# A change to a kernel

A Trainium2 kernel in raw Bass. Each change is traced through the code before it is run; then its result is given, and at the end why.

## The inputs

From the reference program:

~~~python
kernel_name = 'mk_macaron_d1_jaxref_r8_8a7b65'
~~~

The reference program's inputs, by name, type and shape:

~~~text
L0_attn_x: float32 [8, 512, 128]
L0_attn_miu_x: float32 [1, 1, 128]
L0_attn_lambda_: float32 [5, 1, 1, 128]
L0_attn_A_lora: float32 [128, 160]
L0_attn_B_lora: float32 [5, 32, 128]
L0_attn_td_miu: float32 [1, 1, 128]
L0_attn_td_A: float32 [128, 64]
L0_attn_td_B: float32 [64, 128]
L0_attn_u: float32 [2, 64]
L0_attn_Wr: float32 [128, 128]
L0_attn_Wk: float32 [128, 128]
L0_attn_Wv: float32 [128, 128]
L0_attn_Wg: float32 [128, 128]
L0_attn_Wo: float32 [128, 128]
L0_attn_gn_gamma: float32 [128]
L0_attn_gn_beta: float32 [128]
L0_ffn_ln1_w: float32 [128]
L0_ffn_ln1_b: float32 [128]
L0_ffn_w_qkv: float32 [128, 384]
L0_ffn_w_proj: float32 [128, 128]
L0_ffn_ln2_w: float32 [128]
L0_ffn_ln2_b: float32 [128]
L0_ffn_gate_w: float32 [128, 8]
L0_ffn_gate_b: float32 [8]
L0_ffn_w1: float32 [8, 128, 512]
L0_ffn_w2: float32 [8, 512, 128]
~~~

## The kernel

This version passes the check below. Parts that the changes do not touch are left out, as marked.

~~~python
from contextlib import ExitStack
import concourse.bass as bass
from concourse import mybir
F32 = mybir.dt.float32
BF16 = mybir.dt.bfloat16
I32 = mybir.dt.int32
ALU = mybir.AluOpType
ACT = mybir.ActivationFunctionType
AX_X = mybir.AxisListType.X
ds = bass.ds
P = 128
B, T = 8, 512
TOK = B * T
NT = TOK // P
TPB = T // P
# ... lines 16 to 21 stand in the diff
HALF = 64
MAXROW = HALF - SPLITS
STACK = HALF
VW = 32
E, HID = 8, 512
HC = HID // P
SLOTS = TOK // P + E
EPS = 1e-5
RING = 4
SL = 8
ST = NT // SL
SW = ST * P
LATE = 24
def own(nc, name):
    return f"{name}_{nc.next_id()}"
class Phase(ExitStack):
    def __init__(self, nc):
        super().__init__()
        self.nc, self.semaphores = nc, []
    def semaphore(self, name):
        self.semaphores.append(self.nc.alloc_semaphore(own(self.nc, name)))
        return self.semaphores[-1]
    def __exit__(self, *failure):
        if failure[0] is None:
            self.nc.clear_and_free_semaphores(self.semaphores)
# ... lines 47 to 49 left out
    for sem, value in waits:
        eng.wait_ge(sem, value)
    eng.sem_inc(passed, 1)
def pipeline(eng, count, stages, step, unroll=2):
    peeled = -(-(stages + stages % 2 + 2) // unroll) * unroll
    for j in range(peeled):
        step(j, j % unroll, lambda k, j=j: j >= k)
    with eng.Fori(peeled // unroll, count // unroll) as turn:
        for i in range(unroll):
            step(unroll * turn + i, i, lambda k: True)
    for j in range(count, count + stages):
        step(j, j % unroll, lambda k, j=j: j - k < count)
def after(eng, sem, j, back=0, per=1):
    if not isinstance(j, int) or j - back >= 0:
        eng.wait_ge(sem, (j - back + 1) * per)
def after_same_parity(eng, sem, j, i, back=0, per=16):
    if not isinstance(j, int) or j - back >= 0:
        eng.wait_ge(sem, (j - back - i) * (per // 2) + per)
class LayerNorm:
    def __init__(self, nc, ctx, name, tiles, eps, width=P, bufs=1):
        self.nc, self.tiles, self.eps, self.width, self.bufs = nc, tiles, eps, width, bufs
        def sb(what, shape, dt=F32):
            return ctx.enter_context(nc.sbuf_tensor(own(nc, f"{name}_{what}"), shape, dt))
        self.total, self.mean = sb("total", [P, tiles]), sb("mean", [P, tiles])
        self.square_sum, self.power = sb("square_sum", [P, tiles]), sb("power", [P, tiles])
        self.square = sb("square", [P, tiles, width])
        self.var, self.rstd = sb("var", [P, bufs, tiles]), sb("rstd", [P, bufs, tiles])
        self.centered = [sb(f"centered{i}", [P, tiles, width]) for i in range(bufs)]
        def sem(what):
            return ctx.semaphore(f"{name}_{what}")
        self.passed = sem("passed")
        self.mean_step, self.sum_step, self.pool_step = sem("mean_step"), sem("sum_step"), sem("pool_step")
        self.is_centered, self.is_squared = sem("is_centered"), sem("is_squared")
        self.var_ready, self.done = sem("var_ready"), sem("done")
# ... lines 84 to 128 left out
def load_constants(nc, ctx, d, x_all, padding, xs):
    s = {}
    def sb(name, shape, dt=F32):
        s[name] = ctx.enter_context(nc.sbuf_tensor(own(nc, name), shape, dt))
        return s[name]
    def column(name):
        return d["L0_ffn_" + name].rearrange("(c a) -> c a", a=1)
    first = [(sb("ident", [P, P]), d["ident"]), (sb("w_qkv", [P, 3 * P]), d["w_qkv"]),
# ... lines 137 to 161 left out
    loaded, rest_loaded = ctx.semaphore("constants_loaded"), ctx.semaphore("rest_loaded")
    s["padding"] = padding
    s["x_loaded"] = [ctx.semaphore("x_loaded0"), ctx.semaphore("x_loaded1")]
    cast = ctx.semaphore("ident_cast")
    zeros_set, zeroed = ctx.semaphore("zeros_set"), ctx.semaphore("zeroed")
    x_slices = slices_of(d["L0_attn_x"])
    def load_rest(sp):
        with sp.Fori(1, SL // 2) as pair:
            for i in range(2):
                sp.wait_ge(s["x_loaded"][i], 16 * pair)
                here = ds((2 * pair + i) * ST, ST)
                sp.dma_start(x_all[:, here, :], x_slices[:, here, :]).then_inc(s["x_loaded"][i], 16)
    def load_late(sp, part):
# ... lines 175 to 182 left out
        elif part <= E + 4:
            f = part - E - 1
            at = slice(f * LORA, (f + 1) * LORA)
            sp.dma_start(s["B_lora"][at, f, :], d[a + "B_lora"][f]).then_inc(rest_loaded, 16)
# ... lines 187 to 189 left out
    with nc.Block() as block:
        @block.sync
        def _(sp):
            for dst, src in first:
                sp.dma_start(dst[:], src).then_inc(loaded, 16)
            for i in range(2):
                here = slice(i * ST, (i + 1) * ST)
                sp.dma_start(x_all[:, here, :], x_slices[:, here, :]).then_inc(s["x_loaded"][i], 16)
            sp.wait_ge(loaded, 16 * len(first))
            sp.wait_ge(zeros_set, 3)
        @block.vector
        def _(vec):
            vec.wait_ge(loaded, 16 * len(first))
            nc.vector.memset(s["ones"][:], 1.0).then_inc(cast, 1)
            vec.wait_ge(cast, 1)
        @block.gpsimd
        def _(pool):
            nc.gpsimd.memset(s["B_lora"][:], 0.0).then_inc(zeros_set, 1)
# ... lines 208 to 214 stand in the diff
        sems = []
        def sem(name):
            x = ctx.semaphore(name)
            sems.append(x)
            return x
        def sbs(name, shape, dt=F32):
            return [sb(f"{name}{i}", shape, dt) for i in range(2)]
        def sem(name):
            return ctx.semaphore(name)
        stats, moments = sb("stats", [P, ST, 6]), sbs("moments", [P, ST, 2])
        spread, scales, power = sbs("spread", [P, 2, ST]), sbs("scales", [P, 2, ST]), sb("power", [P, 2, ST])
        stats_made, moments_made, spread_made, scales_made, normed = (
            sem("stats_made"), sem("moments_made"), sem("spread_made"), sem("scales_made"), sem("normed"))
        power_set = sem("power_set")
        zn, hT = sbs("zn", [P, ST, P]), sbs("hT", [P, SW])
        parts = {k: sbs(k + "_parts", [P, SPLITS, SW], F32R) for k in "qk"}
        ones_set, turned, h_ready = sem("ones_set"), sem("turned"), sem("h_ready")
        made = {k: sem(k + "_made") for k in "qkv"}
# ... lines 233 to 238 stand in the diff
            def _(sp):
                def step(j, i, present):
                    o = 1 - i
                    if present(3):
                        for k, dram in (("q", qd), ("k", kd)):
# ... lines 244 to 249 stand in the diff
                for k in "qk":
                    for i in range(2):
                        sp.wait_ge(stored[k][i], 16 * SL // 2)
            @block.vector
            def _(vec):
                v = nc.vector
                def moments_of(j, i):
                    after(vec, moments_made, j, 1)
                    for q in range(ST):
                        v.bn_stats(stats[:, q, :], x_all[:, j * ST + q, :] if isinstance(j, int)
                                   else x_all[:, ds(j * ST + q, 1), :].rearrange("p a c -> p (a c)")).then_inc(stats_made, 1)
# ... lines 261 to 266 left out
                    after(vec, scales_made, j, 2)
# ... lines 268 to 270 left out
                def norm(j, i):
                    vec.wait_ge(scales_made, j + 1)
                    after(vec, turned, j, 2)
                    for q in range(ST):
                        x = x_all[:, ds(j * ST + q, 1), :].rearrange("p a c -> p (a c)")
                        z = z_all[:, ds(j * ST + q, 1), :].rearrange("p a c -> p (a c)")
# ... lines 277 to 281 left out
                def step(j, i, present):
                    o = 1 - i
                    if present(0):
                        if load is not None:
                            after_same_parity(vec, s["x_loaded"][i], j, i)
                        moments_of(j, i)
                    if present(1):
                        norm(j - 1, o)
                    if present(3):
                        for k in "qk":
                            after(vec, high[k], j, 3)
                            v.tensor_tensor(parts[k][o][:, 1, :], psX[k][o], parts[k][o][:, 0, :].bitcast(F32),
                                            ALU.subtract).then_inc(low[k], 1)
                pipeline(vec, SL, 3, step)
            @block.scalar
            def _(act):
                a = nc.scalar
                def step(j, i, present):
                    o = 1 - i
                    if present(3):
                        for k in "qk":
                            after(act, made[k], j, 3)
                            after_same_parity(act, stored[k][o], j - 3, o, 2)
                            a.activation(parts[k][o][:, 0, :], psX[k][o], ACT.Copy).then_inc(high[k], 1)
                    if present(2):
                        after(act, turned, j, 2)
                        after(act, made["v"], j, 4)
                        a.activation(hT[i][:], psT[i], ACT.Identity, bias=s["ln1_b"][:, 0:1],
                                     scale=s["ln1_w"][:, 0:1]).then_inc(h_ready, 1)
                    if present(3):
                        after(act, made["v"], j, 3)
                        if isinstance(j, int) and j == 3:
                            act.wait_ge(ones_set, 1)
                        a.activation(v_all[:, ds((j - 3) * ST, ST), :, 0:DK],
                                     psV[o].rearrange("p (t h d) -> p t h d", h=H, d=DK), ACT.Copy).then_inc(v_kept, 1)
                pipeline(act, SL, 3, step)
            @block.gpsimd
            def _(pool):
                g = nc.gpsimd
                def step(j, i, present):
                    if present(0):
# ... lines 323 to 332 stand in the diff
                def step(j, i, present):
                    o = 1 - i
                    if present(3):
                        after(pe, h_ready, j, 3)
                        for m, k in enumerate("qk"):
                            after(pe, low[k], j, 5)
                            t.matmul(psX[k][o], s["w_qkv"][:, m * P:(m + 1) * P], hT[o][:],
                                     start=True, stop=True).then_inc(made[k], 1)
                        after(pe, v_kept, j, 5)
                        for q in range(ST):
                            last = t.matmul(psV[o][:, q * P:(q + 1) * P], hT[o][:, q * P:(q + 1) * P],
                                            s["w_qkv"][:, 2 * P:], start=True, stop=True)
                        last.then_inc(made["v"], 1)
                    if present(2):
                        after(pe, normed, j, 2)
                        for q in range(ST):
# ... lines 349 to 364 stand in the diff
        neg_wide = sb("neg_wide", [P, P], F32R)
        neg_parts = neg_wide[:, 0:NMAX].rearrange("p (e a m) -> p e a m", e=2, a=SPLITS)
        max_rows = [sb(f"max_rows{i}", [P, P], F32R) for i in range(2)]
# ... lines 368 to 375 stand in the diff
        e_ready, e_read = sem("e_ready"), sem("e_read")
        pv_unit = sem("pv_unit")
        split_step, split_done, rows_turned, rows_kept, rows_placed = (
            sem("split_step"), sem("split_done"), sem("rows_turned"), sem("rows_kept"), sem("rows_placed"))
# ... lines 380 to 382 left out
        RINGS, FIRST_RING = 3, 4
# ... lines 384 to 387 left out
        RING = []
# ... lines 389 to 396 left out
        def ring(*user):
            return ps[:, FIRST_RING + RING.index(user) % RINGS, :]
        def half(h):
            return slice(HALF * (h % 2), HALF * (h % 2) + STACK)
        def score_rows(h):
            return slice(HALF * (h % 2), HALF * (h % 2) + MAXROW)
# ... lines 403 to 406 left out
                for g in range(NG):
                    step(b, g, False, False)
            for g in range(NG):
                step(B - 1, g, False, True)
# ... lines 411 to 428 stand in the diff
                        at, rows = HALF * e + MAXROW, SPLITS * PAIRS * TPB
                        sp.dma_start(qs[g][at:at + SPLITS, :, :].bitcast(F32),
                                     max_rows[i][e * rows:(e + 1) * rows, :].bitcast(F32)).then_inc(rows_placed, 16)
                def step(b, g, first, last):
                    G = NG * b + g
                    if not (last and g == NG - 1):
# ... lines 435 to 443 stand in the diff
                else:
                    for b in range(B):
                        for g in range(NG):
                            step(b, g, b == 0, b == B - 1)
                            if 0 < b < B - 1:
                                load[1](sp, NG * (b - 1) + g)
                    load[2](sp)
# ... lines 451 to 465 stand in the diff
                    g_.tensor_copy(vs[g][:, :, :, 0:DK + 1],
                                   v_all[:, ds(b * TPB, TPB), g * GROUP:(g + 1) * GROUP, :]).then_inc(v_staged, 1)
                def split_max(i, group):
                    m = maxima[i][:].rearrange("p e h q -> p e (h q)")
                    turned = [] if isinstance(group, int) and group == 0 else [(rows_turned, group)]
                    wait_apart(pool, pool_passed, (s_read, 8 * group + 8), *turned)
                    g_.tensor_copy(neg_parts[:, :, 0, :], m).then_inc(split_step, 1)
                    wait_apart(pool, pool_passed, (split_step, group + 1))
                    g_.tensor_tensor(neg_parts[:, :, 1, :], m, neg_parts[:, :, 0, :].bitcast(F32),
                                     ALU.subtract).then_inc(split_done, 1)
                def normalize(b, g, count):
                    pool.wait_ge(o_copied, count)
                    g_.tensor_tensor(inv[:], o_rows[:, :, :, DK], minus_one[:], ALU.pow).then_inc(inv_ready, 1)
                    wait_apart(pool, pool_passed, (inv_ready, count))
# ... lines 480 to 486 stand in the diff
                split_max(1, 1)
                def step(b, g, first, last):
                    if not first or g > 0:
                        bb, gg = (b, g - 1) if g else (b - 1, NG - 1)
                        if not last or g == 0:
                            pool.wait_ge(pv_unit, TPB * (NG * b + g))
                            stage(bb + 1, gg)
                        normalize(bb, gg, NG * b + g)
                    if not (last and g >= NG - 2):
                        split_max(g % 2, NG * b + g + 2)
# ... lines 497 to 499 left out
            def _(pe):
                t = nc.tensor
                def score(g, u, h, count):
                    if h % 2 == 0 and not (isinstance(count, int) and count < 2):
                        pe.wait_ge(s_read, count - 1)
                    mm = t.matmul(psS[:, h, :], qs[g][score_rows(h), h // 2, u * P:(u + 1) * P],
                                  ks[g][score_rows(h), h // 2, :], start=True, stop=True)
                    if h % 2:
                        mm.then_inc(s_ready, 1)
                def ring_free(b, g, first, last, *user):
                    G = NG * b + g
                    at = RING.index(user) - RINGS
                    if at < 0 and first and g == 0:
                        return
                    if at >= 0 and RING[at] == ("o",) and first and g == 0:
                        at -= RINGS
                    if at >= 0 and RING[at] == ("m",) and last and g == NG - 1:
                        at -= RINGS
                    group = G if at >= 0 else G - 1
                    before = RING[at]
                    if before[0] == "e":
                        pe.wait_ge(e_read, GROUP * TPB * group + GROUP * before[1] + before[2] + 1)
# ... lines 522 to 525 left out
                def exponent(b, g, first, last, u, n):
                    h = E_ORDER[n]
                    ring_free(b, g, first, last, "e", u, n)
                    t.matmul(ring("e", u, n), ks[g][half(h), h // 2, u * P:(u + 1) * P], qs[g][half(h), h // 2, :],
                             start=True, stop=True).then_inc(e_ready, 1)
                def pv(g, u, unit, part):
                    if part == 0:
                        pe.wait_ge(e_read, 4 * unit + 4)
                    here = slice(part * T // 2, (part + 1) * T // 2)
                    for h in range(GROUP):
                        last = t.matmul(psO[VW * h:VW * (h + 1), here], vs[g][:, u, h, :], probs[u % 2][:, h, here],
# ... lines 537 to 539 left out
                def turn_max(count):
                    pe.wait_ge(split_done, count)
                    t.transpose(ring("m")[:, 0:P], neg_wide[:].bitcast(F32), s["ident"][:]).then_inc(rows_turned, 1)
                def turn_o(count):
                    pe.wait_ge(o_kept, count)
# ... lines 545 to 561 stand in the diff
                    g2, b2 = (g + 2) % NG, (b if g < 2 else b + 1)
                    for u in range(TPB):
                        if u == 0:
                            pe.wait_ge(rows_placed, PLACED * (G + 1))
                            if ahead:
                                pe.wait_ge(loaded[g2], PER_LOAD * (b2 + 1))
# ... lines 568 to 571 left out
                        def values(part):
                            if u > 0:
                                if u == 1 and part == 0:
                                    pe.wait_ge(v_staged, G + 1)
                                    if not (first and g == 0):
                                        pe.wait_ge(o_kept, G)
                                pv(g, u - 1, unit - 1, part)
                            elif not (first and g == 0):
                                pv((g - 1) % NG, TPB - 1, unit - 1, part)
                        ahead_score(0)
                        exponent(b, g, first, last, u, 0)
                        ahead_score(1)
                        exponent(b, g, first, last, u, 1)
# ... lines 585 to 587 left out
                        exponent(b, g, first, last, u, 2)
# ... lines 589 to 604 left out
            def _(act):
                a = nc.scalar
                def keep_rows(i, count):
                    act.wait_ge(rows_turned, count)
                    if not (isinstance(count, int) and count < 3):
                        act.wait_ge(rows_placed, PLACED * (count - 2))
                    a.activation(max_rows[i][0:NMAX, :], ring("m")[0:NMAX, 0:P], ACT.Copy).then_inc(rows_kept, 1)
                def keep_o(count):
                    act.wait_ge(pv_unit, TPB * count)
                    if not (isinstance(count, int) and count < 2):
                        act.wait_ge(o_turned, count - 1)
                    a.activation(oT[:], psO, ACT.Copy).then_inc(o_kept, 1)
                def copy_o(count):
                    act.wait_ge(o_turned, count)
                    if not (isinstance(count, int) and count == 1):
                        act.wait_ge(o_done, count - 1)
                    a.activation(o_rows[:], ring("o").rearrange("p (q h w) -> p q h w", q=TPB, h=GROUP)[:, :, :, 0:DK + 1],
                                 ACT.Copy).then_inc(o_copied, 1)
                keep_rows(0, 1)
                def step(b, g, first, last):
                    G = NG * b + g
                    for u in range(TPB):
                        unit = TPB * G + u
                        if u == 1 and not (first and g == 0):
                            keep_o(G)
                        if u == 1 and not (last and g == NG - 1):
                            keep_rows((g + 1) % 2, G + 2)
                        if u == 2 and not (first and g == 0):
                            copy_o(G)
                        for n, h in enumerate(E_ORDER):
                            act.wait_ge(e_ready, 4 * unit + n + 1)
                            if n == 0 and not (first and g == 0 and u < 2):
                                act.wait_ge(pv_unit, unit - 1)
                            a.activation(probs[u % 2][:, h, :], ring("e", u, n), ACT.Exp,
                                         scale=float(DK) ** -0.5).then_inc(e_read, 1)
                bodies(act, step)
                keep_o(NG * B)
                copy_o(NG * B)
# ... lines 643 to 651 stand in the diff
                        vec.wait_ge(split_done, group - 1)
                    v.tensor_reduce(maxima[i][:, :, pair, u:u + 1], psS[:, 2 * pair:2 * pair + 2, :], AX_X,
                                    ALU.max, negate=True).then_inc(s_read, 1)
                for i in range(2):
                    for u in range(TPB):
                        for pair in range(PAIRS):
                            reduce_pair(i, u, pair, i)
                def step(b, g, first, last):
                    G = NG * b + g
                    ahead = not (last and g >= NG - 2)
                    for u in range(TPB):
                        if ahead:
                            for pair in range(PAIRS):
                                reduce_pair(g % 2, u, pair, G + 2)
                bodies(vec, step)
class Count:
    def __init__(self, sem):
        self.sem, self.n = sem, 0
# ... lines 670 to 673 left out
def project_phase(nc, ps, s, x_all, z_all, rows, expert, first_row, xs):
    with Phase(nc) as ctx:
        def sb(name, shape, dt=F32):
            return ctx.enter_context(nc.sbuf_tensor(own(nc, name), shape, dt))
        def sem(name):
            return ctx.semaphore(name)
        def sbs(name, shape, dt=F32):
# ... lines 681 to 686 left out
        index, base = sb("index", [P, E]), sb("base", [P, E])
# ... lines 688 to 706 left out
        with nc.Block() as block:
            @block.sync
            def _(sp):
                sp.wait_ge(pads_ready, 1)
                for e in range(E):
                    row = sp.value_load(pad_row[0:1, e:e + 1], min_val=0, max_val=E * (TOK + P) - P)
                    sp.dma_start(xs[ds(row, P), :], s["padding"][:, 0, :]).then_inc(padded, 16)
# ... lines 714 to 766 left out
            def _(act):
                a = nc.scalar
                a.activation(rows[:, :, P:], s["token"][:].unsqueeze(2), ACT.Copy).then_inc(numbered, 1)
# ... lines 770 to 783 left out
            def _(vec):
# ... lines 785 to 844 left out
                def first(done):
# ... lines 846 to 852 left out
                def places(j):
# ... lines 854 to 859 left out
                    added = steps.mark(v.tensor_tensor(place[:], r[:, 0:ST * E].rearrange("p (t e) -> p t e", e=E),
# ... lines 861 to 906 left out
                vec.wait_ge(ranks_read, SL)
                v.tensor_copy(pad_row[:], counted[:]).then_inc(pads_ready, 1)
                done = steps.mark(v.tensor_tensor(total[:], counted[:], base[:], ALU.subtract))
                vec.wait_ge(vector_step, done)
                done = steps.mark(v.tensor_tensor(above[:], total[:].unsqueeze(2).broadcast_to([P, E, NT]),
# ... lines 912 to 918 left out
                done = steps.mark(v.tensor_tensor(over[:], c[:, 0:SLOTS].unsqueeze(2).broadcast_to([P, SLOTS, E]),
# ... lines 920 to 924 left out
                done = steps.mark(v.tensor_tensor(over[:], over[:], delta[:].unsqueeze(1).broadcast_to([P, SLOTS, E]), ALU.mult))
# ... lines 926 to 928 left out
                done = steps.mark(v.scalar_tensor_tensor(first_row[:], c[:, 0:SLOTS], float(P), row_f[:], ALU.mult, ALU.add))
                vec.wait_ge(vector_step, done)
            @block.gpsimd
            def _(pool):
                g = nc.gpsimd
                def scatter(j):
                    pool.wait_ge(normed, j + 1)
                    pool.wait_ge(placed, j + 1)
                    for i in range(j * ST, (j + 1) * ST):
                        pool.indirect_dma_start(xs, bass.IndirectOffsetOnAxis(ap=slot[:, i:i + 1], axis=0),
                                                rows[:, i, :], None).then_inc(scattered, 16)
# ... lines 940 to 953 left out
def expert_phase(nc, ps, s, expert, first_row, xs, ys):
    with Phase(nc) as ctx:
        def sb(name, shape, dt=F32):
            return [ctx.enter_context(nc.sbuf_tensor(own(nc, f"{name}{i}"), shape, dt)) for i in range(2)]
        def sem(name):
            return ctx.semaphore(name)
# ... lines 960 to 969 left out
        with nc.Block() as block:
            @block.sync
            def _(sp):
                def load(j, i):
                    row = sp.value_load(first_row[0:1, ds(j, 1)], min_val=0, max_val=E * (TOK + P) + (SLOTS - NT - 1) * P)
                    sp.dma_start(xt[i][:], xs[ds(row, P), :]).then_inc(x_loaded[i], 16)
# ... lines 976 to 1013 left out
                def step(j, i, present):
                    i %= 2
                    o = 1 - i
                    if present(0):
                        after(act, x_turned, j, 0)
                        after(act, first_done, j, 2)
                        a.activation(xT[i][:], psX[i][:, 0:P], ACT.Identity, bias=s["ln2_b"][:, 0:1],
                                     scale=s["ln2_w"][:, 0:1]).then_inc(xT_kept, 1)
                    if present(1):
                        after(act, first_done, j, 1)
                        after(act, second_done, j, 3)
                        a.activation(hidT[o][:].rearrange("p c t -> p (c t)"), psH[o], ACT.Gelu_apprx_tanh).then_inc(hidT_kept, 1)
                pipeline(act, SLOTS, 2, step, unroll=RING)
            @block.vector
            def _(vec):
                v = nc.vector
                def step(j, slot, present):
                    out_slot = (slot - 2) % RING
                    i = slot % 2
                    if present(0):
                        first_expert = vec.value_load(expert[0:1, ds(j, 1)], min_val=0, max_val=E - 1)
                        after(vec, first_done, j, 2)
                        v.tensor_copy(w1_now[i][:].unsqueeze(1), s["w1"][:, ds(first_expert, 1), :]).then_inc(w1_staged, 1)
                    if present(2):
                        after(vec, second_done, j, 2)
                        if not isinstance(j, int) or j >= 2 + RING:
                            vec.wait_ge(y_stored[out_slot], (16 // RING) * (j - 2 - out_slot))
                        v.tensor_copy(yt[out_slot][:], psY[i][:, 0:P]).then_inc(y_kept, 1)
                pipeline(vec, SLOTS, 2, step, unroll=RING)
            @block.gpsimd
            def _(pool):
                def step(j, slot, present):
                    if present(1):
                        tile, at = j - 1, (slot - 1) % RING
                        waits = [(x_loaded[at], (16 // RING) * (tile - at) + 16)]
                        if not isinstance(j, int) or tile >= RING:
                            waits.append((y_stored[at], (16 // RING) * (tile - at)))
                        wait_apart(pool, passed, *waits)
                        nc.gpsimd.tensor_copy(number[at][:], xt[at][:, P:]).then_inc(numbered, 1)
                    if present(2):
                        out_slot = (slot - 2) % RING
                        wait_apart(pool, passed, (y_kept, j - 1), (numbered, j - 1))
                        pool.indirect_dma_start(ys, bass.IndirectOffsetOnAxis(ap=number[out_slot][:], axis=0), yt[out_slot][:], None,
                                                bounds_check=TOK - 1, oob_is_err=False).then_inc(y_stored[out_slot], 16)
# ... lines 1058 to 1060 left out
def combine_phase(nc, x_all, y_all, ys, out):
    with Phase(nc) as ctx:
        y_loaded = [ctx.semaphore(f"y_loaded{j}") for j in range(SL)]
        added, stored = ctx.semaphore("added"), ctx.semaphore("stored")
        slices = [slice(j * ST, (j + 1) * ST) for j in range(SL)]
        with nc.Block() as block:
            @block.sync
            def _(sp):
                for j, here in enumerate(slices):
                    sp.dma_start(y_all[:, here, :], tiles_of(ys)[:, here, :]).then_inc(y_loaded[j], 16)
# ... lines 1071 to 1077 left out
            def _(act):
                for j, here in enumerate(slices):
                    act.wait_ge(added, j + 1)
                    act.dma_start(slices_of(out)[:, here, :], x_all[:, here, :]).then_inc(stored, 16)
                act.wait_ge(stored, 16 * SL)
def load_outputs(sp, y_all, ys, y_loaded):
    def step(j, i, present):
        here = ds(j * ST, ST)
        after_same_parity(sp, y_loaded[i], j, i, 2)
        sp.dma_start(y_all[:, here, :], tiles_of(ys)[:, here, :]).then_inc(y_loaded[i], 16)
    pipeline(sp, SL, 0, step)
class Signal:
    def __init__(self, nc, ctx, name, per=1):
        self.sem, self.per = ctx.semaphore(name), per
    def wait(self, eng, b, k=None):
        eng.wait_ge(self.sem, self.per * b + (self.per if k is None else k) + 1)
    def at(self, b, k=None):
# ... lines 1095 to 1099 left out
LORA = 32
NH, HS = 2, 64
BLOCK = 32
# ... lines 1103 to 1105 left out
def turn_phase(nc, ps, s, x_all, y_all, ys, zT):
    with Phase(nc) as ctx:
        ln = LayerNorm(nc, ctx, "lnr", ST, EPS, bufs=2)
        normed = [ctx.enter_context(nc.sbuf_tensor(own(nc, f"r_normed{i}"), [P, ST, P], F32)) for i in range(2)]
        y_loaded = [ctx.semaphore(f"y_loaded{i}") for i in range(2)]
        added, turned, kept, zero = (ctx.semaphore(n) for n in ("added", "r_turned", "r_kept", "r_zero"))
        with nc.Block() as block:
# ... lines 1113 to 1117 left out
                def step(j, i, present):
                    o = 1 - i
                    if present(0):
                        x = x_all[:, ds(j * ST, ST), :]
                        after_same_parity(vec, y_loaded[i], j, i)
                        nc.vector.scalar_tensor_tensor(x, y_all[:, ds(j * ST, ST), :], 0.5, x, ALU.mult,
                                                       ALU.add).then_inc(added, 1)
                        wait_apart(vec, ln.passed, (added, j + 1))
                        ln.center(vec, j, x, i)
                    if present(1):
                        after(vec, turned, j, 3)
                        ln.scale_on_vector(vec, j - 1, normed[o][:], o)
                    if present(0):
                        ln.variance(vec, j, i)
                pipeline(vec, SL, 1, step)
            @block.scalar
            def _(act):
                def step(j, i, present):
                    o = 1 - i
                    if present(0):
                        ln.squares(act, j, i)
                    if present(1):
                        after(act, turned, j, 1)
                        nc.scalar.activation(zT[:, ds(j - 1, 1), 1:], ps[:, o:o + 1, :], ACT.Copy).then_inc(kept, 1)
# ... lines 1142 to 1146 left out
                def step(j, i, present):
                    ln.power_(pool, j, i)
# ... lines 1149 to 1151 left out
                def step(j, i, present):
                    if present(0):
                        ln.wait_done(pe, j)
                        after(pe, kept, j, 2)
                        for q in range(ST):
                            last = nc.tensor.transpose(ps[:, i, q * P:(q + 1) * P], normed[i][:, q, :], s["ident"][:])
                        last.then_inc(turned, 1)
                pipeline(pe, SL, 0, step)
def recurrence_phase(nc, ps, s, x_all, zT):
    with Phase(nc) as ctx:
        def sb(name, shape, dt=F32):
            return ctx.enter_context(nc.sbuf_tensor(own(nc, "r_" + name), shape, dt))
        def two(name, shape, dt=F32):
# ... lines 1165 to 1170 left out
        passed = {e: ctx.semaphore("r_passed_" + e) for e in ("vec", "pool", "pe")}
# ... lines 1172 to 1219 left out
        started, halved = ctx.semaphore("r_started"), ctx.semaphore("r_halved")
# ... lines 1221 to 1238 left out
        with nc.Block() as block:
            @block.vector
            def _(vec):
# ... lines 1242 to 1310 left out
                def scan_state(b, i):
                    kv_made.wait(vec, b)
                    for c in range(1, TPB):
                        for h in range(NH):
                            at = slice(h * HS, (h + 1) * HS)
                            kv = ps[at, KV_BANK, (c - 1) * P + h * HS:(c - 1) * P + (h + 1) * HS]
                            n = 2 * (c - 1) + h
                            if c == 1:
                                v.tensor_copy(state[0][at, at], kv).then_inc(state_step.sem, 1)
# ... lines 1320 to 1342 left out
                def keep_level(b, l):
                    wait_apart(vec, passed["vec"], level_made.at(b, l + 1), level_kept.at(b, l), near_kept.at(b, 0))
# ... lines 1345 to 1353 left out
            def _(pool):
                g = nc.gpsimd
                users = (td_made, k_made, v_made, r_made, g_made)
                def mix_mixed(f):
                    def part(b, i):
                        x = zT[:, ds(b, 1), 1:].rearrange("p a t -> p (a t)")
                        wait_apart(pool, passed["pool"], shift_ready.at(b, f + 1), users[f].at(b, 0))
# ... lines 1361 to 1389 left out
            def _(act):
# ... lines 1391 to 1439 left out
                def scan_keys(b, i):
# ... lines 1441 to 1447 left out
                    for at, to in ((slice(0, 32), slice(32, 64)), (slice(64, 96), slice(96, 128)), (slice(0, 64), slice(64, 128))):
                        a.activation(aT[at, :, :, to], far[at, :, :, to], ACT.Copy).then_inc(far_kept.sem, 1)
                    level_kept.wait(act, b)
                    for q in range(P // BLOCK):
                        at = slice(q * BLOCK, (q + 1) * BLOCK)
                        a.activation(aT[at, :, :, at], diag[at, :, :, :], ACT.Copy).then_inc(near_kept.sem, 1)
# ... lines 1454 to 1458 left out
            def _(pe):
                t = nc.tensor
                def project(b, bank, weights, f, made, rows=P):
                    mixed_ready.wait(pe, b, f + 1)
                    t.matmul(ps[0:rows, bank, :], weights, mixed[f][:], start=True, stop=True).then_inc(made.sem, 1)
# ... lines 1464 to 1508 left out
                def level(b, i, l):
# ... lines 1510 to 1519 left out
                    for c in range(TPB):
                        for block_ in range(P // BLOCK):
                            for h in range(NH):
                                at = slice(h * HS, (h + 1) * HS)
# ... lines 1524 to 1531 left out
                def scan_far(b, i):
                    bank = LEVEL_BANK
                    for half in (BLOCK, 2 * BLOCK):
                        l = 5 if half == BLOCK else 6
                        wait_apart(pe, passed["pe"], q_next.at(b, l), k_next.at(b, l), level_kept.at(b))
                        q, k = qx[l % 2], kx[l % 2]
                        for c in range(TPB):
                            for first in range(0, P, 2 * half):
                                for h in range(NH):
                                    at = slice(h * HS, (h + 1) * HS)
# ... lines 1542 to 1598 left out
def program(nc, d, out):
    with Phase(nc) as ctx:
        def sb(name, shape, dt=F32):
            return ctx.enter_context(nc.sbuf_tensor(own(nc, name), shape, dt))
        ps = ctx.enter_context(nc.psum_tensor("ps", [P, 8, 512], F32))
        x_all, z_all = sb("x_all", [P, NT, P]), sb("z_all", [P, NT, P])
        rows = sb("rows", [P, NT, P + 1])
        y_all = rows[:, :, 0:P]
        qd = nc.dram_tensor("q_split", (SPLITS * DK, H, TOK), F32, kind="Internal").ap()
        kd = nc.dram_tensor("k_split", (SPLITS * DK, H, TOK), F32, kind="Internal").ap()
        xs = nc.dram_tensor("sorted", (E * (TOK + P) + (SLOTS - NT) * P, P + 1), F32, kind="Internal").ap()
        ys = nc.dram_tensor("expert_out", (TOK, P), F32, kind="Internal").ap()
        padding = sb("padding", [P, SLOTS - NT, P + 1])
        s, *load = load_constants(nc, ctx, d, x_all, padding, xs)
        expert, first_row = sb("expert", [P, SLOTS], I32), sb("first_row", [P, SLOTS], I32)
# ... lines 1614 to 1621 stand in the diff
        with ExitStack() as inner:
            zT = inner.enter_context(nc.sbuf_tensor("zT", [P, B, T + 1], F32))
            turn_phase(nc, ps, s, x_all, y_all, ys, zT)
            recurrence_phase(nc, ps, s, x_all, zT)
        ffn()
        combine_phase(nc, x_all, y_all, ys, out)
# ... lines 1628 to 1630 left out
def kernel(**inputs):
# ... lines 1632 to 1637 left out
    def give(name, a):
        a = _np.ascontiguousarray(a)
        arrays[f"in_{name}"] = a
        d[name] = nc.dram_tensor(f"in_{name}", a.shape, _mybir.dt.from_np(a.dtype), kind="ExternalInput").ap()
# ... lines 1642 to 1644 left out
    for i in range(0, 2 * P, P):
        w[:, i:i + P] = w[:, i:i + P].reshape(P, H, DK).transpose(0, 2, 1).reshape(P, P)
# ... lines 1647 to 1665 left out
~~~

## The check

Each version is built for the chip and then run in the instruction-level simulator with its race detector on. The run must end, and the outputs must be finite and agree with the reference within bounds. A version can fail by a data race, a semaphore race, a deadlock, NaN or inf, wrong values, a read of memory that it has not written, or a refusal by the build. The simulator fills memory that was never written with NaN and refuses most reads of bytes that still belong to an earlier tile.

## Change 1, to the kernel above

~~~diff
--- before.py
+++ after.py
@@ -16,6 +16,7 @@
 H, DK = 16, 8
 GROUP = 4
 NG = H // GROUP
+PAIRS = GROUP // 2
 F32R = mybir.dt.float32r
 SPLITS = 2
 ROWS = SPLITS * SPLITS * DK
@@ -208,7 +209,36 @@
             nc.gpsimd.memset(padding[:, :, 0:P], 0.0).then_inc(zeros_set, 1)
             nc.gpsimd.memset(padding[:, :, P:], float(TOK)).then_inc(zeros_set, 1)
     return s, load_rest, load_late, wait_rest
-def qkv_phase(nc, ps, s, x_all, z_all, v_all, qd, kd, load=None):
+class Stacks:
+    def __init__(self, nc, ctx, semaphores, qd, kd):
+        def sb(name, shape, dt=F32):
+            return ctx.enter_context(nc.sbuf_tensor(own(nc, name), shape, dt))
+        self.q = [sb(f"q_stack{i}", [P, PAIRS, T], F32R) for i in range(NG)]
+        self.k = [sb(f"k_stack{i}", [P, PAIRS, T], F32R) for i in range(NG)]
+        self.v = [sb(f"v_stack{i}", [P, TPB, GROUP, VW]) for i in range(NG)]
+        self.loaded = [semaphores(own(nc, f"stack_loaded{i}")) for i in range(NG)]
+        self.constants_set = semaphores(own(nc, "constants_set"))
+        self.qd, self.kd = qd, kd
+    def load_group(self, sp, b, g):
+        def rows(dram, first, count, e):
+            heads = dram.rearrange("c (n p e) t -> c n p e t", p=PAIRS, e=2)
+            return heads[first:first + count, g, :, e, ds(b * T, T)]
+        for e in range(2):
+            for a in range(SPLITS):
+                row = HALF * e + a * SPLITS * DK
+                sp.dma_start(self.q[g][row:row + SPLITS * DK, :, :].bitcast(F32),
+                             rows(self.qd, 0, SPLITS * DK, e)).then_inc(self.loaded[g], 16)
+                for at in (row, row + DK):
+                    sp.dma_start(self.k[g][at:at + DK, :, :].bitcast(F32),
+                                 rows(self.kd, a * DK, DK, e)).then_inc(self.loaded[g], 16)
+    def set_constants(self, pool, g_, i):
+        for e in range(2):
+            g_.memset(self.q[i][HALF * e + ROWS:HALF * e + MAXROW, :, :].bitcast(F32), 0.0).then_inc(self.constants_set, 1)
+            g_.memset(self.k[i][HALF * e + ROWS:HALF * e + STACK, :, :].bitcast(F32), 1.0).then_inc(self.constants_set, 1)
+        pool.wait_ge(self.constants_set, 5 * i + 4)
+        g_.memset(self.v[i][:], 0.0).then_inc(self.constants_set, 1)
+        pool.wait_ge(self.constants_set, 5 * i + 5)
+def qkv_phase(nc, ps, s, x_all, z_all, v_all, qd, kd, stacks, load=None):
     with Phase(nc) as ctx:
         def sb(name, shape, dt=F32):
             return ctx.enter_context(nc.sbuf_tensor(own(nc, name), shape, dt))
@@ -233,6 +263,7 @@
         high, low = ({k: sem(k + w) for k in "qk"} for w in ("_high", "_low"))
         v_kept, stored = sem("v_kept"), {k: [sem(k + "_stored0"), sem(k + "_stored1")] for k in "qk"}
         psT, psV = [ps[:, i, :] for i in range(2)], [ps[:, 6 + i, :] for i in range(2)]
+        FIRST_LOADS = (4, 5, 8, 9)
         psX = {"q": [ps[:, 2 + i, :] for i in range(2)], "k": [ps[:, 4 + i, :] for i in range(2)]}
         with nc.Block() as block:
             @block.sync
@@ -244,6 +275,10 @@
                             after(sp, low[k], j, 3)
                             sp.dma_start(dram.rearrange("(c i) h t -> (i h) c t", i=DK)[:, :, ds((j - 3) * SW, SW)],
                                          parts[k][o][:].bitcast(F32)).then_inc(stored[k][o], 16)
+                    if isinstance(j, int) and j in FIRST_LOADS:
+                        for k in "qk":
+                            sp.wait_ge(stored[k][0], 16)
+                        stacks.load_group(sp, 0, FIRST_LOADS.index(j))
                 if load is not None:
                     load[0](sp)
                 pipeline(sp, SL, 3, step)
@@ -323,10 +358,14 @@
                         pool.wait_ge(spread_made, j + 1)
                         after(pool, normed, j, 2)
                         g.tensor_tensor(scales[i][:], spread[i][:], power[:], ALU.pow).then_inc(scales_made, 1)
+                    if 2 <= j < 2 + NG:
+                        pool.wait_ge(scales_made, j + 1)
+                        stacks.set_constants(pool, g, j - 2)
                 g.memset(power[:], -0.5).then_inc(power_set, 1)
                 pool.wait_ge(power_set, 1)
                 g.memset(v_all[:, :, :, DK:], 1.0).then_inc(ones_set, 1)
-                pipeline(pool, SL, 0, step)
+                for j in range(SL):
+                    step(j, j % 2, lambda k: True)
             @block.tensor
             def _(pe):
                 t = nc.tensor
@@ -349,16 +388,13 @@
                             last = t.transpose(psT[i][:, q * P:(q + 1) * P], zn[i][:, q, :], s["ident"][:])
                         last.then_inc(turned, 1)
                 pipeline(pe, SL, 3, step)
-def attention_phase(nc, ps, s, v_all, y_all, qd, kd, load=None):
+def attention_phase(nc, ps, s, v_all, y_all, stacks, load=None):
     with Phase(nc) as ctx:
         def sb(name, shape, dt=F32):
             return ctx.enter_context(nc.sbuf_tensor(own(nc, name), shape, dt))
         def sem(name):
             return ctx.semaphore(name)
-        PAIRS = GROUP // 2
-        qs = [sb(f"q_stack{i}", [P, PAIRS, T], F32R) for i in range(NG)]
-        ks = [sb(f"k_stack{i}", [P, PAIRS, T], F32R) for i in range(NG)]
-        vs = [sb(f"v_stack{i}", [P, TPB, GROUP, VW]) for i in range(NG)]
+        qs, ks, vs, loaded = stacks.q, stacks.k, stacks.v, stacks.loaded
         probs = [sb(f"probs{i}", [P, GROUP, T]) for i in range(2)]
         maxima = [sb(f"maxima{i}", [P, 2, PAIRS, TPB]) for i in range(2)]
         NMAX = 2 * SPLITS * PAIRS * TPB
@@ -368,8 +404,7 @@
         oT = sb("oT", [P, T])
         o_rows, inv = sb("o_rows", [P, TPB, GROUP, DK + 1]), sb("inv", [P, TPB, GROUP])
         minus_one = sb("minus_one", [P, TPB, GROUP])
-        k_set, q_set, v_set = sem("k_set"), sem("q_set"), sem("v_set")
-        loaded = [sem(f"stack_loaded{i}") for i in range(NG)]
+        v_set = sem("v_set")
         pool_passed, pe_passed = sem("pool_passed"), sem("pe_passed")
         v_staged = sem("v_staged")
         s_ready, s_read = sem("s_ready"), sem("s_read")
@@ -411,18 +446,6 @@
         with nc.Block() as block:
             @block.sync
             def _(sp):
-                def load_group(b, g):
-                    def rows(dram, first, count, e):
-                        heads = dram.rearrange("c (n p e) t -> c n p e t", p=PAIRS, e=2)
-                        return heads[first:first + count, g, :, e, ds(b * T, T)]
-                    for e in range(2):
-                        for a in range(SPLITS):
-                            row = HALF * e + a * SPLITS * DK
-                            sp.dma_start(qs[g][row:row + SPLITS * DK, :, :].bitcast(F32),
-                                         rows(qd, 0, SPLITS * DK, e)).then_inc(loaded[g], 16)
-                            for at in (row, row + DK):
-                                sp.dma_start(ks[g][at:at + DK, :, :].bitcast(F32),
-                                             rows(kd, a * DK, DK, e)).then_inc(loaded[g], 16)
                 def place(g, i, count):
                     sp.wait_ge(rows_kept, count)
                     for e in range(2):
@@ -435,9 +458,7 @@
                         place((g + 1) % NG, (g + 1) % 2, G + 2)
                     if not last:
                         sp.wait_ge(e_ready, GROUP * TPB * (G + 1))
-                        load_group(b + 1, g)
-                for g in range(NG):
-                    load_group(0, g)
+                        stacks.load_group(sp, b + 1, g)
                 place(0, 0, 1)
                 if load is None:
                     bodies(sp, step)
@@ -451,15 +472,7 @@
             @block.gpsimd
             def _(pool):
                 g_ = nc.gpsimd
-                for i in range(NG):
-                    for e in range(2):
-                        g_.memset(qs[i][HALF * e + ROWS:HALF * e + MAXROW, :, :].bitcast(F32), 0.0).then_inc(q_set, 1)
-                for i in range(2, NG):
-                    for e in range(2):
-                        g_.memset(ks[i][HALF * e + ROWS:HALF * e + STACK, :, :].bitcast(F32), 1.0).then_inc(q_set, 1)
-                pool.wait_ge(q_set, 3 * NG)
-                for i in range(NG):
-                    g_.memset(vs[i][:], 0.0).then_inc(v_set, 1)
+                pool.wait_ge(stacks.constants_set, 5 * NG)
                 g_.memset(neg_wide[:, NMAX:].bitcast(F32), 0.0).then_inc(v_set, 1)
                 g_.memset(minus_one[:], -1.0).then_inc(v_set, 1)
                 def stage(b, g):
@@ -480,7 +493,7 @@
                     g_.tensor_tensor(y_all[:, ds(b * TPB, TPB), g * GROUP * DK:(g + 1) * GROUP * DK].rearrange(
                         "p q (h d) -> p q h d", h=GROUP), o_rows[:, :, :, 0:DK],
                         inv[:].unsqueeze(3).broadcast_to([P, TPB, GROUP, DK]), ALU.mult).then_inc(o_done, 1)
-                pool.wait_ge(v_set, NG + 2)
+                pool.wait_ge(v_set, 2)
                 for g in range(NG):
                     stage(0, g)
                 split_max(0, 0)
@@ -545,17 +558,15 @@
                     for q in range(TPB):
                         last = t.transpose(ring("o")[:, q * P:(q + 1) * P], oT[:, q * P:(q + 1) * P], s["ident"][:])
                     last.then_inc(o_turned, 1)
+                pe.wait_ge(stacks.constants_set, 5 * NG)
                 for i in range(2):
-                    pe.wait_ge(k_set, 2 * (i + 1))
-                    pe.wait_ge(q_set, 2 * (i + 1))
                     pe.wait_ge(loaded[i], PER_LOAD)
                     for u in range(TPB):
                         for h in range(GROUP):
                             score(i, u, h, 8 * i + 2 * u + h // 2)
                     if i == 0:
-                        pe.wait_ge(v_set, NG + 2)
+                        pe.wait_ge(v_set, 2)
                         turn_max(1)
-                pe.wait_ge(q_set, 3 * NG)
                 def step(b, g, first, last):
                     G = NG * b + g
                     ahead = not (last and g >= NG - 2)
@@ -643,9 +654,6 @@
             @block.vector
             def _(vec):
                 v = nc.vector
-                for i in range(2):
-                    for e in range(2):
-                        v.memset(ks[i][HALF * e + ROWS:HALF * e + STACK, :, :].bitcast(F32), 1.0).then_inc(k_set, 1)
                 def reduce_pair(i, u, pair, group):
                     vec.wait_ge(s_ready, 8 * group + 2 * u + pair + 1)
                     if u == 0 and pair == 0 and not (isinstance(group, int) and group < 2):
@@ -1614,8 +1622,9 @@
         def ffn(load=None):
             with ExitStack() as inner:
                 v_all = inner.enter_context(nc.sbuf_tensor(own(nc, "v_all"), [P, NT, H, DK + 1], F32))
-                qkv_phase(nc, ps, s, x_all, z_all, v_all, qd, kd, load)
-                attention_phase(nc, ps, s, v_all, y_all, qd, kd, load)
+                stacks = Stacks(nc, inner, ctx.semaphore, qd, kd)
+                qkv_phase(nc, ps, s, x_all, z_all, v_all, qd, kd, stacks, load)
+                attention_phase(nc, ps, s, v_all, y_all, stacks, load)
             project_phase(nc, ps, s, x_all, z_all, rows, expert, first_row, xs)
             expert_phase(nc, ps, s, expert, first_row, xs, ys)
         ffn(load)
~~~

### Trace

1. The hunks in order.
- `PAIRS` becomes global.
- New class `Stacks`: SBUF `q_stack`, `k_stack`, `v_stack` (NG = 4 each), semaphores `stack_loaded0..3` and `constants_set`, methods `load_group` and `set_constants`. `qkv_phase` takes `stacks`.
- `FIRST_LOADS = (4, 5, 8, 9)`.
- qkv sync step: at those j, it waits `stored[k][0] >= 16` and loads batch 0 of one group from `qd`, `kd`.
- qkv GpSimd: `set_constants(j - 2)` at j = 2..5; a Python loop replaces `pipeline`.
- `attention_phase` takes its stacks and `loaded` from `stacks`.
- `k_set`, `q_set` and the local `loaded` go.
- The local `load_group` goes.
- The four batch-0 loads leave the attention phase.
- Attention GpSimd: the stack memsets go; a wait `constants_set >= 5 * NG` comes.
- The GpSimd `v_set` wait drops from NG + 2 to 2.
- PE: one `constants_set` wait replaces the `k_set`, `q_set` waits; `v_set` 2.
- The VectorE memsets of `ks[0..1]` go.
- `ffn` builds `Stacks(nc, inner, ctx.semaphore, qd, kd)`: buffers live in `inner`, semaphores in the program's `Phase`.

2. Are all of j = 4, 5, 8, 9 Python integers on the sync engine? `pipeline(sp, SL, 3, step)` gives peeled = ceil((3 + 1 + 2) / 2) * 2 = 6. So j = 0..5 are peeled, `Fori(3, 4)` covers j = 6, 7, and the tail covers j = 8, 9, 10. All four values are met, one group each, g = 0, 1, 2, 3. Each `loaded[g]` gets 2 × 2 × 3 = 12 DMAs, 192, from the same code that fed `PER_LOAD` before.

3. Do the early loads read DRAM that is written? ST = 32 / 8 = 4 and SW = 512 = T, so batch 0 is slice 0. Slice 0 is stored at j = 3, where i = 1 and o = 0, raising `stored[k][0]` to 16. The wait `sp.wait_ge(stored[k][0], 16)` at j = 4 holds the load until that store has landed for both q and k. The load reads `ds(b * T, T)` = tokens 0..511. Later stores write `ds((j - 3) * SW, SW)`, tokens 512 and up, disjoint bytes.

4. Can a different store meet that wait? `stored[k][0]` is raised at j = 3, 5, 7, 9 (slices 0, 2, 4, 6). At j = 4 only the j = 3 store is issued, so 16 can only mean slice 0. At j = 5 the store of slice 2 is issued just before the wait for 16, but this engine already saw 16 at j = 4, before issuing it. The waits at j = 5, 8, 9 are therefore met by the first store. The same holds through the data chain: the slice-2 store waits `low >= 3`, which follows `high >= 3`, which follows ScalarE's `after_same_parity(act, stored[k][o], 2, 0, 2)` = 16. No ambiguity is left.

5. The load rows are `HALF * e + a * SPLITS * DK` with 16 rows each: partitions 0..31 and 64..95, for q and for k. ROWS = 2 × 2 × 8 = 32 and MAXROW = 62. The memsets cover q 32..61 and 96..125, and k 32..63 and 96..127. The partitions are disjoint, so no order is needed. The memset operands are those of the removed GpSimd lines, in SBUF, starting at 32 and 96; `ks[0..1]` only move from VectorE to GpSimd.

6. Counts of `constants_set`. Each call raises it 2 × 2 + 1 = 5 times. For i = 0 the waits are 4 and 5, for i = 1 they are 9 and 10, and for i = 3 they are 19 and 20. Every wait equals the total issued so far by the one engine, so no order among memsets is assumed. The final value 20 equals `5 * NG`. The wait `scales_made >= j + 1` is met by GpSimd's own `tensor_tensor` of that step. The old `pipeline(pool, SL, 0, step)` also ran j = 0..7 with i = j % 2, so the other counts are unchanged.

7. Waits that left with the removed blocks. `q_set` and `k_set` are replaced by `constants_set >= 20` on PE and GpSimd. `v_set` now gets two increments, `neg_wide` and `minus_one`, and both waits ask for 2. `stage` writes `vs[g]` after the GpSimd wait for 20, so it follows the zero fill. `place` writes q rows 62, 63, 126, 127, which neither memset nor load touches. On a fresh semaphore set, the first `score` reads rows 0..61 only after 20 and `loaded[i] >= PER_LOAD`.

8. Who clears the new semaphores? `Phase.__exit__` calls `clear_and_free_semaphores` on its own list. Before the change `loaded` belonged to the attention `Phase` and was cleared at its end. Now `ctx.semaphore` of `program` owns it until the program ends. `program` calls `ffn(load)` and later `ffn()`. Would the second call meet stale values, 192 × 8 = 1536 on `loaded` and 20 on `constants_set`? Each call constructs a new `Stacks`, and `semaphore` runs `alloc_semaphore(own(...))`. The first set is not freed, so the second is distinct and starts fresh. The cost is 10 semaphores held long; the Trainium skill, "Trainium Kernel Development and Optimization", gives 256 per core. The largest phase's count stands in lines left out.

9. DMAs in flight at the end of the qkv block. The sync engine ends by waiting `stored[k][i] >= 64` only. The loads of j = 8 and 9 are not awaited there. Their semaphores are not in the qkv list, so the phase's clear does not touch them. Their destinations live in `inner` and are not reused. In attention, PE waits `loaded[0]`, `loaded[1] >= 192` in the prologue. At b = 0, g = 0 and 1, g2 = 2, 3 and b2 = 0, so it waits `loaded[g2] >= PER_LOAD` before scoring those groups. The reload of group g for batch 1 waits `e_ready >= 16 * (G + 1)`, which follows those PE waits. At most one load per semaphore is outstanding.

10. Do the stacks land on bytes still in use? They are allocated after `v_all` and before the qkv buffers, so they alias nothing in that phase. In the second call they take bytes of the finished recurrence phase, as `v_all` does. How blocks are fenced is partly in lines left out. The first stack write at j = 2 follows `spread_made >= 3` from VectorE in this phase, and the first load follows the slice-0 store.

11. Space per partition in the qkv phase. The stacks add 8 × 4096 + 4 × 2048 = 40960 bytes. Already live: `x_all`, `z_all` 32768; `rows` 16512; `padding` 8 × 129 × 4 = 4128; `v_all` 32 × 16 × 9 × 4 = 18432. The constants are partly left out, so the full total cannot be formed. A comparison can. The qkv buffers are `zn` 4096, `hT` 4096, `parts` 4 × 4096 = 16384 and small statistics, about 24.5 KiB. The attention phase of the passing version held the same 40960 beside `probs` 16384, `oT` 2048, `neg_wide` 512, `max_rows` 1024, `o_rows` 576, about 20.5 KiB. The new peak is thus about 4 KiB above a peak that fitted. The visible sum is near 135 KiB against roughly 208 KiB usable, which leaves about 70 KiB for the constants.

12. Weighing. No printed line gives a certain fault. The riskiest new access is the read of `qd`, `kd` inside the qkv phase, closed by `sp.wait_ge(stored[k][0], 16)` at j = 4. Next come the unawaited loads across the phase end, closed by the long-lived `loaded` and the PE waits. The open risk is space: the qkv phase now holds about 4 KiB more than the attention phase that fitted, and its full total depends on unseen constants. The version is expected to pass.

Verdict before the run: it passes the check (chance of passing: 70 in 100).

### Result

The version passed the check. It also gave the right result on a Trainium2 chip.

## Why change 1 passed

A near version failed with a data race:

~~~text
RaceCondition: Serialization hazard (Pool instruction with Q7 core 2 writing SBUF partitions 32-47 then Pool instruction with Q7 core 0 writing SBUF partitions 32-47): the earlier instruction is Pool instruction #13 and engine Pool is only synchronized with Pool instructions through #11 when the current instruction issues; two Q7 cores both reading, or both writing, the same 16 SBUF partitions at the same time can corrupt data and hang the Pool engine (seen on trn2 hardware). Make the Pool engine wait for the earlier instruction's completion before it issues the current one.
Earlier instruction:
[cut]
~~~

From that version to this one:

~~~diff
--- before.py
+++ after.py
@@ -232,9 +232,11 @@
                     sp.dma_start(self.k[g][at:at + DK, :, :].bitcast(F32),
                                  rows(self.kd, a * DK, DK, e)).then_inc(self.loaded[g], 16)
-    def set_constants(self, g_, i):
+    def set_constants(self, pool, g_, i):
         for e in range(2):
             g_.memset(self.q[i][HALF * e + ROWS:HALF * e + MAXROW, :, :].bitcast(F32), 0.0).then_inc(self.constants_set, 1)
             g_.memset(self.k[i][HALF * e + ROWS:HALF * e + STACK, :, :].bitcast(F32), 1.0).then_inc(self.constants_set, 1)
+        pool.wait_ge(self.constants_set, 5 * i + 4)
         g_.memset(self.v[i][:], 0.0).then_inc(self.constants_set, 1)
+        pool.wait_ge(self.constants_set, 5 * i + 5)
 def qkv_phase(nc, ps, s, x_all, z_all, v_all, qd, kd, stacks, load=None):
     with Phase(nc) as ctx:
@@ -358,5 +360,6 @@
                         g.tensor_tensor(scales[i][:], spread[i][:], power[:], ALU.pow).then_inc(scales_made, 1)
                     if 2 <= j < 2 + NG:
-                        stacks.set_constants(g, j - 2)
+                        pool.wait_ge(scales_made, j + 1)
+                        stacks.set_constants(pool, g, j - 2)
                 g.memset(power[:], -0.5).then_inc(power_set, 1)
                 pool.wait_ge(power_set, 1)
~~~

The fragile place is `set_constants`, where GpSimd memsets with different start partitions now follow one another. In a Pool compute instruction the Q7 cores count from the operand's start partition. A memset of `q[i]` or `k[i]` starting at partition 32 therefore puts core 0 on partitions 32-47. An instruction starting at partition 0, such as the `scales` `tensor_tensor` or the `v[i]` memset, puts core 2 there. The rule comes from the message: two cores writing the same 16 partitions at once is a hazard, even in different tensors. The Trainium skill, "GPSIMD Engine Reference", adds that consecutive Pool instructions are no barrier between cores.

The near version lacked three waits. Its message shows core 2 first, then core 0, on partitions 32-47. The pair is likely the `scales` write at j = 2 and the first `q` memset behind it. `pool.wait_ge(scales_made, j + 1)` now separates them.

The wait for `5 * i + 4` covers the reverse order, the stack memsets before the `v[i]` memset (not run alone). The wait for `5 * i + 5` lets the engine see each call's last increment before it continues. The four stack memsets share core-to-partition maps within 32-63 and within 96-127, so they need no wait among themselves. The old code had `pool.wait_ge(q_set, 3 * NG)` before the `vs` memsets.

The trace in hindsight. The pass was forecast without naming the Q7 core hazard. Step 6 counted the `constants_set` waits correctly (4, 5 up to 19, 20) but treated them as counts only, and it checked `scales_made >= j + 1` only for being met. Steps 3, 4, 7, 8 and 9 closed the load and semaphore risks.

The visible sum of step 11 stands: 32768 + 16512 + 4128 + 18432 + 40960 + 24576 = 137376 bytes, 134 KiB, and the omitted `expert` and `first_row` add only 320 bytes. Its "about 20.5 KiB" is slightly high: the listed attention buffers sum to 20544 bytes, 20.1 KiB, and the gap of about 4 KiB holds. 

Steps 8, 10 and 11 rested on left-out lines. The result settles the SBUF peak, the semaphore count and the fencing between phases.

To carry over. When GpSimd instructions are moved or interleaved, compare the start partition of each one's output, and of its inputs, with those of its neighbours.
